# A change to a kernel

A Trainium2 kernel in Tile for eight cores. Each change is traced through the code before it is run; then its result is given, and at the end why.

## The inputs

From the reference program:

~~~python
kernel_name = 'mk_macaron_d2_jaxref_r8_792da3'
~~~

The reference program's inputs, by name, type and shape, before any split over the cores:

~~~text
L0_attn_x: bfloat16 [1, 2048, 128]
L0_attn_wq: bfloat16 [128, 128]
L0_attn_wk: bfloat16 [128, 128]
L0_attn_wv: bfloat16 [128, 128]
L0_attn_wo: bfloat16 [128, 128]
L0_attn_bo: bfloat16 [128]
L0_ffn_Wr: bfloat16 [8, 128]
L0_ffn_W1: bfloat16 [8, 128, 512]
L0_ffn_b1: bfloat16 [8, 512]
L0_ffn_Wo: bfloat16 [512, 128]
L0_ffn_bo: bfloat16 [128]
L0_ffn_gamma: bfloat16 [128]
L0_ffn_beta: bfloat16 [128]
L1_attn_W: bfloat16 [384, 128]
L1_attn_b: bfloat16 [384]
L1_ffn_W1: bfloat16 [512, 128]
L1_ffn_b1: bfloat16 [512]
L1_ffn_W2: bfloat16 [128, 512]
L1_ffn_b2: bfloat16 [128]
~~~

## The kernel

This version passes the check below.

~~~python
import concourse.bass as bass
import concourse.tile as tile
from concourse import mybir
from concourse.kernels.custom_comms.mesh import (
    tile_mesh_allgather_device,
    tile_mesh_alltoall_device,
)
F32 = mybir.dt.float32
F16 = mybir.dt.float16
BF16 = mybir.dt.bfloat16
AX = mybir.AxisListType.X
OP = mybir.AluOpType
ACT = mybir.ActivationFunctionType
GROUPS = [list(range(8))]
D = 128
SCALE = 8.0**-0.5
BIG = -1.0e30
def input_shard_spec():
    col8 = (None, ("core_a", "core_b", "hbm"))
    return {"L0_attn_wq": col8, "L0_attn_wk": col8, "L0_attn_wv": col8}
def kernel(tc: tile.TileContext, ins: dict, outs: list) -> None:
    nc = tc.nc
    out = outs[0]
    pid = nc.sync.partition_id()
    from contextlib import ExitStack
    es = ExitStack()
    with es:
        const = es.enter_context(tc.sbuf_pool(name="const", bufs=1))
        work = es.enter_context(tc.sbuf_pool(name="work", bufs=2))
        ppool = es.enter_context(tc.sbuf_pool(name="ppool", bufs=8))
        ps_s = es.enter_context(tc.psum_pool(name="ps_s", bufs=3))
        ps_t = es.enter_context(tc.psum_pool(name="ps_t", bufs=3))
        ps_c = es.enter_context(tc.psum_pool(name="ps_c", bufs=1))
        ps_m = es.enter_context(tc.psum_pool(name="ps_m", bufs=1))
        xb = const.tile([128, 2, D], BF16, name="xb")
        xsrc = ins["L0_attn_x"][0].rearrange("(k r p) d -> r p k d", k=2, r=8, p=128)
        nc.sync.dma_start(out=xb[:], in_=xsrc[bass.ds(pid, 1)].rearrange("o p k d -> p (o k) d"))
        w1 = const.tile([128, 8, 512], BF16, name="w1")
        w1src = ins["L0_ffn_W1"][:].rearrange("e h i -> h e i")
        for q in range(4):
            eng = nc.sync if q % 2 == 0 else nc.scalar
            eng.dma_start(out=w1[:, 2 * q : 2 * q + 2, :], in_=w1src[:, 2 * q : 2 * q + 2, :])
        wr = const.tile([8, D], BF16, name="wr")
        nc.scalar.dma_start(out=wr[:], in_=ins["L0_ffn_Wr"][:, :])
        b1e = const.tile([8, 512], BF16, name="b1e")
        nc.scalar.dma_start(out=b1e[:], in_=ins["L0_ffn_b1"][:, :])
        woe = const.tile([128, 4, D], BF16, name="woe")
        nc.sync.dma_start(out=woe[:], in_=ins["L0_ffn_Wo"][:].rearrange("(b f) d -> f b d", f=128))
        rows = const.tile([1, 4 * D + 512], BF16, name="rows")
        nc.scalar.dma_start(out=rows[:, 0:D], in_=ins["L0_ffn_bo"][:].unsqueeze(0))
        nc.scalar.dma_start(out=rows[:, D : 2 * D], in_=ins["L0_attn_bo"][:].unsqueeze(0))
        nc.scalar.dma_start(out=rows[:, 2 * D : 3 * D], in_=ins["L1_ffn_b2"][:].unsqueeze(0))
        nc.scalar.dma_start(out=rows[:, 3 * D : 3 * D + 512], in_=ins["L1_ffn_b1"][:].unsqueeze(0))
        gb = const.tile([1, 2 * D], BF16, name="gb")
        nc.sync.dma_start(out=gb[:, 0:D], in_=ins["L0_ffn_gamma"][:].unsqueeze(0))
        nc.sync.dma_start(out=gb[:, D : 2 * D], in_=ins["L0_ffn_beta"][:].unsqueeze(0))
        wqkv = const.tile([128, 3, 16], BF16, name="wqkv")
        nc.sync.dma_start(out=wqkv[:, 0, :], in_=ins["L0_attn_wq"][:, :])
        nc.sync.dma_start(out=wqkv[:, 1, :], in_=ins["L0_attn_wk"][:, :])
        nc.sync.dma_start(out=wqkv[:, 2, :], in_=ins["L0_attn_wv"][:, :])
        wo = const.tile([128, D], BF16, name="wo")
        nc.sync.dma_start(out=wo[:], in_=ins["L0_attn_wo"][:, :])
        w3 = const.tile([16, 3, D], BF16, name="w3")
        w3src = ins["L1_attn_W"][:].rearrange("(i r o) c -> r o i c", i=3, r=8, o=16)
        nc.sync.dma_start(out=w3[:], in_=w3src[bass.ds(pid, 1)].rearrange("u o i c -> (u o) i c"))
        b3 = const.tile([16, 3], BF16, name="b3")
        b3src = ins["L1_attn_b"][:].rearrange("(i r o) -> r o i", i=3, r=8, o=16)
        nc.sync.dma_start(
            out=b3[:], in_=b3src[bass.ds(pid, 1)].rearrange("u o i -> (u o) i"),
            allow_slow_non_contiguous=True,
        )
        f1 = const.tile([128, 4, D], BF16, name="f1")
        nc.scalar.dma_start(out=f1[:], in_=ins["L1_ffn_W1"][:].rearrange("(b f) c -> f b c", f=128))
        f2 = const.tile([128, 512], BF16, name="f2")
        nc.scalar.dma_start(out=f2[:], in_=ins["L1_ffn_W2"][:, :])
        idb = const.tile([128, 128], BF16, name="idb")
        nc.gpsimd.memset(idb[:], 0.0)
        nc.gpsimd.affine_select(
            out=idb[:], in_=idb[:], compare_op=OP.not_equal, fill=1.0, base=0,
            pattern=[[-1, 128]], channel_multiplier=1,
        )
        id16 = const.tile([128, 128], F16, name="id16")
        nc.gpsimd.tensor_copy(out=id16[:], in_=idb[:])
        mask_ts = const.tile([128, 128], BF16, name="mask_ts")
        nc.gpsimd.memset(mask_ts[:], 0.0)
        nc.gpsimd.affine_select(
            out=mask_ts[:], in_=mask_ts[:], compare_op=OP.is_ge, fill=BIG, base=0,
            pattern=[[-1, 128]], channel_multiplier=1,
        )
        mask_st = const.tile([128, 128], BF16, name="mask_st")
        nc.gpsimd.memset(mask_st[:], 0.0)
        nc.gpsimd.affine_select(
            out=mask_st[:], in_=mask_st[:], compare_op=OP.is_ge, fill=BIG, base=0,
            pattern=[[1, 128]], channel_multiplier=-1,
        )
        ones = const.tile([128, 512], BF16, name="ones")
        nc.vector.memset(ones[:], 1.0)
        onesf = const.tile([128, 128], F32, name="onesf")
        nc.vector.memset(onesf[:], 1.0)
        floor8 = const.tile([128, 8], F32, name="floor8")
        nc.vector.memset(floor8[:], -3.0e38)
        mhalf = const.tile([128, 2], F32, name="mhalf")
        nc.vector.memset(mhalf[:], -0.5)
        x = const.tile([128, 2, D], F32, name="x")
        nc.vector.tensor_copy(out=x[:], in_=xb[:])
        def psum_m(name):
            return ps_m.tile([128, 512], F32, name=name, tag="m")
        def rstd_of(mv, n, eps):
            ve = work.tile([128, n], F32, name="ve", tag=f"ve{n}")
            nc.gpsimd.tensor_scalar(
                out=ve[:], in0=mv[:, :, 1], scalar1=eps, scalar2=None, op0=OP.add
            )
            rs = work.tile([128, n], F32, name="rs", tag=f"rs{n}")
            nc.gpsimd.tensor_tensor(out=rs[:], in0=ve[:], in1=mhalf[:, 0:n], op=OP.pow)
            return rs
        def stats(srcs, eps):
            n = len(srcs)
            st = work.tile([128, n, 6], F32, name="st", tag=f"st{n}")
            mv = work.tile([128, n, 2], F32, name="mv", tag=f"mv{n}")
            for i, s in enumerate(srcs):
                nc.vector.bn_stats(out=st[:, i, :], in_=s)
                nc.vector.bn_aggr(out=mv[:, i, :], in_=st[:, i, :])
            return mv, rstd_of(mv, n, eps)
        def layernorm16(ks):
            mv, rs = stats([x[:, k, :] for k in ks], 1e-5)
            xn = work.tile([128, len(ks), D], F16, name="xn", tag=f"xn{len(ks)}")
            for i, k in enumerate(ks):
                nc.vector.tensor_scalar(
                    out=xn[:, i, :], in0=x[:, k, :], scalar1=mv[:, i, 0:1],
                    scalar2=rs[:, i : i + 1], op0=OP.subtract, op1=OP.mult,
                )
            return xn
        def transpose16(xn, n):
            pt = ps_m.tile([128, n, 128], F16, name="pt", tag="m")
            for i in range(n):
                nc.tensor.transpose(pt[:, i, :], xn[:, i, :], id16[:])
            xt = work.tile([128, n, 128], F16, name="xt", tag=f"xt{n}")
            nc.vector.tensor_copy(out=xt[:], in_=pt[:])
            return xt
        pg = psum_m("pg")
        nc.tensor.matmul(pg[:, 0 : 2 * D], lhsT=ones[0:1, 0:128], rhs=gb[:], start=True, stop=True)
        gbB = const.tile([128, 2, D], F32, name="gbB")
        nc.vector.tensor_scalar(
            out=gbB[:], in0=pg[:, 0 : 2 * D].rearrange("p (a d) -> p a d", a=2),
            scalar1=0.5, scalar2=None, op0=OP.mult,
        )
        pw = ps_m.tile([128, 8], BF16, name="pw", tag="m")
        nc.tensor.transpose(pw[:], wr[:], idb[0:8, 0:8])
        wrT = const.tile([128, 8], BF16, name="wrT")
        nc.vector.tensor_copy(out=wrT[:], in_=pw[:])
        def moe(ks):
            n = len(ks)
            xn = layernorm16(ks)
            xt = transpose16(xn, n)
            pl = ps_m.tile([128, n, 8], F32, name="pl", tag="m")
            for i in range(n):
                nc.tensor.matmul(pl[:, i, :], lhsT=xt[:, i, :], rhs=wrT[:], start=True, stop=True)
            mask = work.tile([128, n, 8], F16, name="mask", tag=f"mask{n}")
            for i in range(n):
                pm = work.tile([128, 9], F32, name="pm")
                nc.gpsimd.memset(pm[:, 0:1], -3.0e38)
                nc.vector.tensor_tensor_scan(
                    out=pm[:, 1:9], data0=pl[:, i, :], data1=floor8[:], initial=-3.0e38,
                    op0=OP.max, op1=OP.max,
                )
                ge = work.tile([128, 9], F32, name="ge")
                nc.vector.tensor_scalar(
                    out=ge[:], in0=pm[:], scalar1=pm[:, 8:9], scalar2=None, op0=OP.is_ge
                )
                nc.vector.tensor_tensor(
                    out=mask[:, i, :], in0=ge[:, 1:9], in1=ge[:, 0:8], op=OP.subtract
                )
            pmt = ps_m.tile([8, n, 128], F16, name="pmt", tag="m")
            for i in range(n):
                nc.tensor.transpose(pmt[:, i, :], mask[:, i, :], id16[:])
            mT = work.tile([8, n, 128], F16, name="mT", tag=f"mT{n}")
            nc.scalar.copy(out=mT[:], in_=pmt[:])
            xm = work.tile([128, 8, n, 128], F16, name="xm", tag=f"xm{n}")
            for i in range(n):
                dg = work.tile([128, 8, 128], F16, name="dg")
                for e in range(8):
                    eng = nc.vector if e % 2 == 0 else nc.gpsimd
                    eng.tensor_scalar(
                        out=dg[:, e, :], in0=id16[:], scalar1=mask[:, i, e : e + 1],
                        scalar2=1.0, op0=OP.mult, op1=OP.mult,
                    )
                for half in range(2):
                    px = ps_t.tile([128, 512], F32, name="px", tag="t")
                    nc.tensor.matmul(
                        px[:], lhsT=xn[:, i, :],
                        rhs=dg[:, 4 * half : 4 * half + 4, :], start=True, stop=True,
                    )
                    dst = xm[:, 4 * half : 4 * half + 4, i, :]
                    src = px[:].rearrange("p (e t) -> p e t", e=4)
                    if half == 0:
                        nc.vector.tensor_copy(out=dst, in_=src)
                    else:
                        nc.scalar.copy(out=dst, in_=src)
            g = work.tile([128, 4, n, 128], F16, name="g", tag=f"g{n}")
            for f in range(0, 4):
                ph = ps_s.tile([128, n, 128], F32, name="ph", tag="s")
                for e in range(8):
                    nc.tensor.matmul(
                        ph[:], lhsT=w1[:, e, 128 * f : 128 * f + 128], rhs=xm[:, e, :, :],
                        start=e == 0, stop=False,
                    )
                nc.tensor.matmul(
                    ph[:], lhsT=b1e[:, 128 * f : 128 * f + 128], rhs=mT[:], start=False, stop=True
                )
                nc.scalar.activation(out=g[:, f, :, :], in_=ph[:], func=ACT.Gelu)
            py = ps_m.tile([128, n, D], F32, name="py", tag="m")
            for i in range(n):
                for f in range(4):
                    nc.tensor.matmul(
                        py[:, i, :], lhsT=g[:, f, i, :], rhs=woe[:, f, :], start=f == 0, stop=False
                    )
                nc.tensor.matmul(
                    py[:, i, :], lhsT=ones[0:1, 0:128], rhs=rows[:, 0:D], start=False, stop=False
                )
                nc.tensor.matmul(py[:, i, :], lhsT=xt[:, i, :], rhs=id16[:], start=False, stop=True)
            mv, rs = stats([py[:, i, :] for i in range(n)], 1e-12)
            for i, k in enumerate(ks):
                xbeta = work.tile([128, D], F32, name="xbeta")
                nc.gpsimd.tensor_tensor(out=xbeta[:], in0=x[:, k, :], in1=gbB[:, 1, :], op=OP.add)
                yg = work.tile([128, D], F32, name="yg")
                nc.vector.scalar_tensor_tensor(
                    out=yg[:], in0=py[:, i, :], scalar=mv[:, i, 0:1], in1=gbB[:, 0, :],
                    op0=OP.subtract, op1=OP.mult,
                )
                nc.vector.scalar_tensor_tensor(
                    out=x[:, k, :], in0=yg[:], scalar=rs[:, i : i + 1], in1=xbeta[:],
                    op0=OP.mult, op1=OP.add,
                )
        w1q = const.tile([128, 512], F16, name="w1q")
        w2q = const.tile([128, 4, D], F16, name="w2q")
        def quantize(src_flat, dst, name):
            s = work.tile([128, 1], F32, name="qs")
            nc.vector.tensor_reduce(out=s[:], in_=src_flat, axis=AX, op=OP.add, apply_absolute_value=True)
            pq = psum_m("pq")
            nc.tensor.matmul(pq[:, 0:1], lhsT=onesf[:], rhs=s[:], start=True, stop=True)
            thr = work.tile([128, 2], F32, name="thr")
            nc.vector.tensor_scalar(
                out=thr[:, 0:1], in0=pq[:, 0:1], scalar1=0.5 / 65536, scalar2=0.5e-5, op0=OP.mult, op1=OP.add
            )
            nc.vector.tensor_scalar(
                out=thr[:, 1:2], in0=thr[:, 0:1], scalar1=-1.0, scalar2=None, op0=OP.mult
            )
            lo = work.tile([128, 512], F16, name="qlo")
            nc.vector.tensor_scalar(out=lo[:], in0=src_flat, scalar1=thr[:, 1:2], scalar2=None, op0=OP.is_lt)
            qt = work.tile([128, 512], F16, name="qt")
            nc.vector.scalar_tensor_tensor(
                out=qt[:], in0=src_flat, scalar=thr[:, 0:1], in1=lo[:], op0=OP.is_gt, op1=OP.subtract
            )
            pt = ps_m.tile([128, 4, 128], F16, name="pqt", tag="m")
            for b in range(4):
                nc.tensor.transpose(pt[:, b, :], qt[:, 128 * b : 128 * b + 128], id16[:])
            nc.vector.tensor_copy(out=dst, in_=pt[:])
        def ffn(ks):
            n = len(ks)
            xn = layernorm16(ks)
            xt = transpose16(xn, n)
            h = work.tile([128, 4, n, 128], F16, name="h", tag=f"h{n}")
            for i in range(n):
                ph = ps_m.tile([128, 4, 128], F32, name="pf", tag="m")
                for f in range(4):
                    nc.tensor.matmul(
                        ph[:, f, :], lhsT=w1q[:, 128 * f : 128 * f + 128], rhs=xt[:, i, :], start=True, stop=False
                    )
                    nc.tensor.matmul(
                        ph[:, f, :], lhsT=rows[:, 3 * D + 128 * f : 3 * D + 128 * f + 128],
                        rhs=ones[0:1, 0:128], start=False, stop=True,
                    )
                nc.scalar.activation(out=h[:, :, i, :], in_=ph[:], func=ACT.Relu)
                po = ps_m.tile([128, D], F32, name="po", tag="m")
                for f in range(4):
                    nc.tensor.matmul(po[:], lhsT=h[:, f, i, :], rhs=w2q[:, f, :], start=f == 0, stop=False)
                nc.tensor.matmul(
                    po[:], lhsT=ones[0:1, 0:128], rhs=rows[:, 2 * D : 3 * D], start=False, stop=True
                )
                k = ks[i]
                nc.vector.scalar_tensor_tensor(
                    out=x[:, k, :], in0=po[:], scalar=0.5, in1=x[:, k, :], op0=OP.mult, op1=OP.add
                )
        class Attn:
            pass
        def make_attn(idx):
            a = Attn()
            a.idx = idx
            a.wq = const.tile([128, 128], BF16, name=f"wq{idx}")
            a.wk = const.tile([128, 128], BF16, name=f"wk{idx}")
            a.wv = const.tile([128, 16], BF16, name=f"wv{idx}")
            a.kb = const.tile([128, 1], F32, name=f"kb{idx}")
            a.qb = const.tile([128, 1], F32, name=f"qb{idx}")
            nc.gpsimd.memset(a.wq[:], 0.0)
            nc.gpsimd.memset(a.wk[:], 0.0)
            a.mneg = [const.tile([128, 128], F16, name=f"mneg{idx}_{j}") for j in range(16)]
            for j in range(16):
                nc.gpsimd.memset(a.mneg[j][:], 0.0)
            nc.gpsimd.memset(a.kb[:], 1.0)
            nc.gpsimd.affine_select(
                out=a.kb[:], in_=a.kb[:], compare_op=OP.is_equal, fill=0.0, base=-72,
                pattern=[[0, 1]], channel_multiplier=1,
            )
            t2 = const.tile([128, 1], F32, name=f"kbt{idx}")
            nc.gpsimd.memset(t2[:], 1.0)
            nc.gpsimd.affine_select(
                out=t2[:], in_=t2[:], compare_op=OP.is_equal, fill=0.0, base=-104,
                pattern=[[0, 1]], channel_multiplier=1,
            )
            nc.gpsimd.tensor_tensor(out=a.kb[:], in0=a.kb[:], in1=t2[:], op=OP.add)
            if idx == 0:
                nc.gpsimd.tensor_copy(
                    out=wview(a.wq), in_=wqkv[:, 0, :].rearrange("p (h d) -> p h d", h=2).unsqueeze(1).broadcast_to([128, 2, 2, 8])
                )
                nc.gpsimd.tensor_copy(
                    out=wview(a.wk), in_=wqkv[:, 1, :].rearrange("p (h d) -> p h d", h=2).unsqueeze(1).broadcast_to([128, 2, 2, 8])
                )
                nc.gpsimd.tensor_copy(out=a.wv[:], in_=wqkv[:, 2, :])
                a.bvB = None
            else:
                p3 = ps_m.tile([128, 3, 16], BF16, name="p3", tag="m")
                for i in range(3):
                    nc.tensor.transpose(p3[:, i, :], w3[:, i, :], idb[0:16, 0:16])
                for i, w in ((0, a.wq), (1, a.wk)):
                    nc.vector.tensor_copy(
                        out=wview(w), in_=p3[:, i, :].rearrange("p (h d) -> p h d", h=2).unsqueeze(1).broadcast_to([128, 2, 2, 8])
                    )
                nc.vector.tensor_copy(out=a.wv[:], in_=p3[:, 2, :])
                sel = const.tile([16, 128], BF16, name="sel")
                nc.gpsimd.memset(sel[:], 0.0)
                nc.gpsimd.tensor_copy(
                    out=wview(sel),
                    in_=idb[0:16, 0:16].rearrange("p (h d) -> p h d", h=2).unsqueeze(1).broadcast_to([16, 2, 2, 8]),
                )
                pb = psum_m("pb")
                nc.tensor.matmul(pb[:, 0:2], lhsT=sel[:], rhs=b3[:, 0:2], start=True, stop=True)
                nc.vector.tensor_copy(out=a.qb[:], in_=pb[:, 0:1])
                nc.vector.scalar_tensor_tensor(
                    out=a.kb[:], in0=pb[:, 1:2], scalar=SCALE, in1=a.kb[:], op0=OP.mult, op1=OP.add
                )
                dv = const.tile([16, 16], F32, name="dv")
                nc.vector.tensor_scalar(
                    out=dv[:], in0=idb[0:16, 0:16], scalar1=b3[:, 2:3], scalar2=None, op0=OP.mult
                )
                pv = psum_m("pvb")
                nc.tensor.matmul(pv[:, 0:16], lhsT=onesf[0:16, :], rhs=dv[:], start=True, stop=True)
                a.bvB = const.tile([128, 16], F32, name="bvB")
                nc.vector.tensor_copy(out=a.bvB[:], in_=pv[:, 0:16])
            a.k = [const.tile([128, 512], F16, name=f"k{idx}_{t}") for t in range(4)]
            a.qs = [const.tile([64, 512], F16, name=f"qs{idx}_{t}") for t in range(4)]
            a.qt = [const.tile([128, 512], F16, name=f"qt{idx}_{t}") for t in range(4)]
            a.v = [const.tile([128, 4, 2, 9], F16, name=f"v{idx}_{t}") for t in range(4)]
            for t in range(4):
                nc.gpsimd.memset(a.v[t][:], 1.0)
            a.xall = [const.tile([128, 8, 128], F16, name=f"xall{idx}_{k}") for k in range(2)]
            a.send = [const.tile([128, 8, 16], F16, name=f"send{idx}_{k}") for k in range(2)]
            a.recv = [const.tile([128, 8, 16], F16, name=f"recv{idx}_{k}") for k in range(2)]
            return a
        def wview(w):
            return w[:].rearrange("p (c h z) -> p c h z", c=2, h=2)[:, :, :, 0:8]
        def gather(a, k):
            xn = layernorm16([k])
            xt = transpose16(xn, 1)
            tile_mesh_allgather_device(
                tc, a.xall[k][:], xt[:, 0, :], "R p f -> S p R f", replica_groups=GROUPS
            )
        def project(a, T):
            xa = a.xall[T // 2][:, 4 * (T % 2) : 4 * (T % 2) + 4, :]
            pk = ps_m.tile([128, 512], F32, name="pk", tag="m")
            nc.tensor.matmul(pk[:], lhsT=a.wk[:], rhs=xa, start=True, stop=True)
            nc.scalar.activation(
                out=a.k[T][:], in_=pk[:], func=ACT.Identity, scale=SCALE, bias=a.kb[:, 0:1]
            )
            pq = ps_m.tile([128, 512], F32, name="pqq", tag="m")
            nc.tensor.matmul(pq[:], lhsT=a.wq[:], rhs=xa, start=True, stop=True)
            if a.bvB is None:
                nc.scalar.copy(out=a.qs[T][:], in_=pq[0:64, :])
            else:
                nc.scalar.activation(
                    out=a.qs[T][:], in_=pq[0:64, :], func=ACT.Identity, bias=a.qb[0:64, 0:1]
                )
            pv = ps_m.tile([128, 4, 2, 8], F32, name="pvv", tag="m")
            for b in range(4):
                nc.tensor.matmul(
                    pv[:, b, :, :], lhsT=xa[:, b, :], rhs=a.wv[:], start=True, stop=True
                )
            if a.bvB is None:
                nc.vector.tensor_copy(out=a.v[T][:, :, :, 0:8], in_=pv[:])
            else:
                nc.vector.tensor_tensor(
                    out=a.v[T][:, :, :, 0:8], in0=pv[:],
                    in1=a.bvB[:].rearrange("p (h d) -> p h d", h=2).unsqueeze(1).broadcast_to([128, 4, 2, 8]),
                    op=OP.add,
                )
        def maxes(a, T):
            for i in range(4):
                j = 4 * T + i
                nch = T + 1
                part = work.tile([128, 2, 4], F32, name="part")
                mdst = a.mneg[j][:].rearrange("p (g z) -> p g z", g=4)[:, 2:4, 8]
                for c in range(nch):
                    w = 512 if c < T else 128 * (i + 1)
                    for h in range(2):
                        p = ps_s.tile([128, 512], F32, name="psS", tag="s")
                        diag = c == T
                        nc.tensor.matmul(
                            p[:, 0:w], lhsT=a.qs[T][32 * h : 32 * h + 32, 128 * i : 128 * i + 128],
                            rhs=a.k[c][32 * h : 32 * h + 32, 0:w], start=True, stop=True,
                        )
                        if diag:
                            nc.tensor.matmul(
                                p[:, 128 * i : 128 * i + 128], lhsT=idb[:], rhs=mask_ts[:],
                                start=False, stop=True, skip_group_check=True,
                            )
                        if nch == 1:
                            nc.vector.tensor_reduce(
                                out=mdst[:, h : h + 1], in_=p[:, 0:w], axis=AX, op=OP.max, negate=True
                            )
                        else:
                            nc.vector.tensor_reduce(
                                out=part[:, h, c : c + 1], in_=p[:, 0:w], axis=AX, op=OP.max
                            )
                if nch > 1:
                    nc.vector.tensor_reduce(
                        out=mdst, in_=part[:, :, 0:nch], axis=AX, op=OP.max, negate=True
                    )
            xa = a.xall[T // 2][:, 4 * (T % 2) : 4 * (T % 2) + 4, :]
            pq = ps_m.tile([128, 512], F32, name="pq2", tag="m")
            nc.tensor.matmul(pq[:], lhsT=a.wq[:], rhs=xa, start=True, stop=True)
            for i in range(4):
                nc.tensor.matmul(
                    pq[:, 128 * i : 128 * i + 128], lhsT=a.mneg[4 * T + i][:], rhs=id16[:],
                    start=False, stop=True, skip_group_check=True,
                )
            if a.bvB is None:
                nc.scalar.copy(out=a.qt[T][64:128, :], in_=pq[64:128, :])
            else:
                nc.scalar.activation(
                    out=a.qt[T][64:128, :], in_=pq[64:128, :], func=ACT.Identity, bias=a.qb[64:128, 0:1]
                )
        zero16 = const.tile([128, 128], F16, name="zero16")
        nc.vector.memset(zero16[:], 0.0)
        def exps(a, T):
            ctx = ps_c.tile([128, 4, 2, 9], F32, name="ctx", tag="c")
            nc.tensor.matmul(
                ctx[:].rearrange("p a b c -> p (a b c)"), lhsT=zero16[:], rhs=ones[:, 0:72],
                start=True, stop=True, skip_group_check=True,
            )
            for b in range(4 * T + 4):
                i0 = max(0, b - 4 * T)
                off = 128 * i0
                for h in range(2):
                    lo = 64 + 32 * h
                    p = ps_t.tile([128, 512], F32, name="psT", tag="t")
                    diag = b >= 4 * T
                    nc.tensor.matmul(
                        p[:, off:512],
                        lhsT=a.k[b // 4][lo : lo + 32, 128 * (b % 4) : 128 * (b % 4) + 128],
                        rhs=a.qt[T][lo : lo + 32, off:512], start=True, stop=True,
                    )
                    if diag:
                        nc.tensor.matmul(
                            p[:, off : off + 128], lhsT=idb[:], rhs=mask_st[:],
                            start=False, stop=True, skip_group_check=True,
                        )
                    pt = ppool.tile([128, 512], F16, name="pexp", tag="pexp")
                    nc.scalar.activation(out=pt[:, off:512], in_=p[:, off:512], func=ACT.Exp)
                    for i in range(i0, 4):
                        nc.tensor.matmul(
                            ctx[:, i, h, :], lhsT=pt[:, 128 * i : 128 * i + 128],
                            rhs=a.v[b // 4][:, b % 4, h, :], start=False, stop=True,
                            skip_group_check=True,
                        )
            rc = work.tile([128, 4, 2], F32, name="rc")
            nc.vector.reciprocal(out=rc[:], in_=ctx[:, :, :, 8])
            dst = a.send[T // 2][:, 4 * (T % 2) : 4 * (T % 2) + 4, :].rearrange("p r (h d) -> p r h d", h=2)
            nc.vector.tensor_tensor(
                out=dst, in0=ctx[:, :, :, 0:8], in1=rc[:].unsqueeze(3).broadcast_to([128, 4, 2, 8]), op=OP.mult
            )
        def back(a, k):
            tile_mesh_alltoall_device(tc, a.recv[k][:], a.send[k][:], replica_groups=GROUPS)
            if a.idx == 0:
                ct = transpose16(a.recv[k][:].rearrange("p r c -> p (r c)").unsqueeze(1), 1)
                po = psum_m("pao")
                nc.tensor.matmul(po[:, 0:D], lhsT=ct[:, 0, :], rhs=wo[:], start=True, stop=False)
                nc.tensor.matmul(
                    po[:, 0:D], lhsT=ones[0:1, 0:128], rhs=rows[:, D : 2 * D], start=False, stop=True
                )
                nc.vector.tensor_tensor(out=x[:, k, :], in0=x[:, k, :], in1=po[:, 0:D], op=OP.add)
            else:
                nc.vector.tensor_tensor(
                    out=x[:, k, :], in0=x[:, k, :],
                    in1=a.recv[k][:].rearrange("p r c -> p (r c)"), op=OP.add,
                )
        a0 = make_attn(0)
        moe([0, 1])
        gather(a0, 0)
        gather(a0, 1)
        a1 = make_attn(1)
        quantize(f1[:].rearrange("p b c -> p (b c)"), w1q[:].rearrange("p (b f) -> p b f", b=4), "f1")
        quantize(f2[:], w2q[:], "f2")
        def mid(k):
            back(a0, k)
            moe([k])
            ffn([k])
            gather(a1, k)
        project(a0, 0)
        project(a0, 1)
        maxes(a0, 0)
        maxes(a0, 1)
        exps(a0, 0)
        project(a0, 2)
        project(a0, 3)
        maxes(a0, 2)
        exps(a0, 1)
        mid(0)
        maxes(a0, 3)
        exps(a0, 2)
        exps(a0, 3)
        project(a1, 0)
        project(a1, 1)
        mid(1)
        maxes(a1, 0)
        maxes(a1, 1)
        exps(a1, 0)
        exps(a1, 1)
        back(a1, 0)
        ffn([0])
        project(a1, 2)
        project(a1, 3)
        maxes(a1, 2)
        exps(a1, 2)
        maxes(a1, 3)
        exps(a1, 3)
        back(a1, 1)
        ffn([1])
        xo = const.tile([128, 2, D], BF16, name="xo")
        nc.vector.tensor_copy(out=xo[:], in_=x[:])
        xg = const.tile([128, 8, 2 * D], BF16, name="xg")
        tile_mesh_allgather_device(
            tc, xg[:], xo[:].rearrange("p k d -> p (k d)"), "R p f -> S p R f", replica_groups=GROUPS
        )
        osrc = out[0].rearrange("(k r p) d -> p r k d", k=2, r=8, p=128)
        xgv = xg[:].rearrange("p r (k d) -> p r k d", k=2)
        for k in range(2):
            eng = nc.sync if k == 0 else nc.scalar
            eng.dma_start(out=osrc[:, :, k, :], in_=xgv[:, :, k, :])
~~~

## The check

Each version is built for the chip and then run in the instruction-level simulator with its race detector on. The run must end, and the outputs must be finite and agree with the reference within bounds. A version can fail by a data race, a semaphore race, a deadlock, NaN or inf, wrong values, a read of memory that it has not written, or a refusal by the build. The simulator fills memory that was never written with NaN and refuses most reads of bytes that still belong to an earlier tile. Tile gives a tile its slot at its first write; tiles of one tag take their slots in the order in which the code first writes them, while other ready work may be reordered; a deadlock over slots is found when the kernel is built.

## Change 1, to the kernel above

~~~diff
--- before.py
+++ after.py
@@ -31,7 +31,7 @@
         ps_s = es.enter_context(tc.psum_pool(name="ps_s", bufs=3))
         ps_t = es.enter_context(tc.psum_pool(name="ps_t", bufs=3))
         ps_c = es.enter_context(tc.psum_pool(name="ps_c", bufs=1))
-        ps_m = es.enter_context(tc.psum_pool(name="ps_m", bufs=1))
+        ps_m = ps_s
         xb = const.tile([128, 2, D], BF16, name="xb")
         xsrc = ins["L0_attn_x"][0].rearrange("(k r p) d -> r p k d", k=2, r=8, p=128)
         nc.sync.dma_start(out=xb[:], in_=xsrc[bass.ds(pid, 1)].rearrange("o p k d -> p (o k) d"))
@@ -81,17 +81,11 @@
         )
         id16 = const.tile([128, 128], F16, name="id16")
         nc.gpsimd.tensor_copy(out=id16[:], in_=idb[:])
-        mask_ts = const.tile([128, 128], BF16, name="mask_ts")
+        mask_ts = const.tile([128, 512], BF16, name="mask_ts")
         nc.gpsimd.memset(mask_ts[:], 0.0)
         nc.gpsimd.affine_select(
-            out=mask_ts[:], in_=mask_ts[:], compare_op=OP.is_ge, fill=BIG, base=0,
+            out=mask_ts[:, 384:512], in_=mask_ts[:, 384:512], compare_op=OP.is_ge, fill=BIG, base=0,
             pattern=[[-1, 128]], channel_multiplier=1,
-        )
-        mask_st = const.tile([128, 128], BF16, name="mask_st")
-        nc.gpsimd.memset(mask_st[:], 0.0)
-        nc.gpsimd.affine_select(
-            out=mask_st[:], in_=mask_st[:], compare_op=OP.is_ge, fill=BIG, base=0,
-            pattern=[[1, 128]], channel_multiplier=-1,
         )
         ones = const.tile([128, 512], BF16, name="ones")
         nc.vector.memset(ones[:], 1.0)
@@ -104,7 +98,7 @@
         x = const.tile([128, 2, D], F32, name="x")
         nc.vector.tensor_copy(out=x[:], in_=xb[:])
         def psum_m(name):
-            return ps_m.tile([128, 512], F32, name=name, tag="m")
+            return ps_m.tile([128, 512], F32, name=name, tag="s")
         def rstd_of(mv, n, eps):
             ve = work.tile([128, n], F32, name="ve", tag=f"ve{n}")
             nc.gpsimd.tensor_scalar(
@@ -131,7 +125,7 @@
                 )
             return xn
         def transpose16(xn, n):
-            pt = ps_m.tile([128, n, 128], F16, name="pt", tag="m")
+            pt = ps_m.tile([128, n, 128], F16, name="pt", tag="s")
             for i in range(n):
                 nc.tensor.transpose(pt[:, i, :], xn[:, i, :], id16[:])
             xt = work.tile([128, n, 128], F16, name="xt", tag=f"xt{n}")
@@ -144,7 +138,7 @@
             out=gbB[:], in0=pg[:, 0 : 2 * D].rearrange("p (a d) -> p a d", a=2),
             scalar1=0.5, scalar2=None, op0=OP.mult,
         )
-        pw = ps_m.tile([128, 8], BF16, name="pw", tag="m")
+        pw = ps_m.tile([128, 8], BF16, name="pw", tag="s")
         nc.tensor.transpose(pw[:], wr[:], idb[0:8, 0:8])
         wrT = const.tile([128, 8], BF16, name="wrT")
         nc.vector.tensor_copy(out=wrT[:], in_=pw[:])
@@ -152,7 +146,7 @@
             n = len(ks)
             xn = layernorm16(ks)
             xt = transpose16(xn, n)
-            pl = ps_m.tile([128, n, 8], F32, name="pl", tag="m")
+            pl = ps_m.tile([128, n, 8], F32, name="pl", tag="s")
             for i in range(n):
                 nc.tensor.matmul(pl[:, i, :], lhsT=xt[:, i, :], rhs=wrT[:], start=True, stop=True)
             mask = work.tile([128, n, 8], F16, name="mask", tag=f"mask{n}")
@@ -170,7 +164,7 @@
                 nc.vector.tensor_tensor(
                     out=mask[:, i, :], in0=ge[:, 1:9], in1=ge[:, 0:8], op=OP.subtract
                 )
-            pmt = ps_m.tile([8, n, 128], F16, name="pmt", tag="m")
+            pmt = ps_m.tile([8, n, 128], F16, name="pmt", tag="s")
             for i in range(n):
                 nc.tensor.transpose(pmt[:, i, :], mask[:, i, :], id16[:])
             mT = work.tile([8, n, 128], F16, name="mT", tag=f"mT{n}")
@@ -208,7 +202,7 @@
                     ph[:], lhsT=b1e[:, 128 * f : 128 * f + 128], rhs=mT[:], start=False, stop=True
                 )
                 nc.scalar.activation(out=g[:, f, :, :], in_=ph[:], func=ACT.Gelu)
-            py = ps_m.tile([128, n, D], F32, name="py", tag="m")
+            py = ps_m.tile([128, n, D], F32, name="py", tag="s")
             for i in range(n):
                 for f in range(4):
                     nc.tensor.matmul(
@@ -251,7 +245,7 @@
             nc.vector.scalar_tensor_tensor(
                 out=qt[:], in0=src_flat, scalar=thr[:, 0:1], in1=lo[:], op0=OP.is_gt, op1=OP.subtract
             )
-            pt = ps_m.tile([128, 4, 128], F16, name="pqt", tag="m")
+            pt = ps_m.tile([128, 4, 128], F16, name="pqt", tag="s")
             for b in range(4):
                 nc.tensor.transpose(pt[:, b, :], qt[:, 128 * b : 128 * b + 128], id16[:])
             nc.vector.tensor_copy(out=dst, in_=pt[:])
@@ -261,7 +255,7 @@
             xt = transpose16(xn, n)
             h = work.tile([128, 4, n, 128], F16, name="h", tag=f"h{n}")
             for i in range(n):
-                ph = ps_m.tile([128, 4, 128], F32, name="pf", tag="m")
+                ph = ps_m.tile([128, 4, 128], F32, name="pf", tag="s")
                 for f in range(4):
                     nc.tensor.matmul(
                         ph[:, f, :], lhsT=w1q[:, 128 * f : 128 * f + 128], rhs=xt[:, i, :], start=True, stop=False
@@ -271,7 +265,7 @@
                         rhs=ones[0:1, 0:128], start=False, stop=True,
                     )
                 nc.scalar.activation(out=h[:, :, i, :], in_=ph[:], func=ACT.Relu)
-                po = ps_m.tile([128, D], F32, name="po", tag="m")
+                po = ps_m.tile([128, D], F32, name="po", tag="s")
                 for f in range(4):
                     nc.tensor.matmul(po[:], lhsT=h[:, f, i, :], rhs=w2q[:, f, :], start=f == 0, stop=False)
                 nc.tensor.matmul(
@@ -283,6 +277,8 @@
                 )
         class Attn:
             pass
+        mneg = const.tile([128, 8, 128], F16, name="mneg")
+        nc.vector.memset(mneg[:], 0.0)
         def make_attn(idx):
             a = Attn()
             a.idx = idx
@@ -293,44 +289,41 @@
             a.qb = const.tile([128, 1], F32, name=f"qb{idx}")
             nc.gpsimd.memset(a.wq[:], 0.0)
             nc.gpsimd.memset(a.wk[:], 0.0)
-            a.mneg = [const.tile([128, 128], F16, name=f"mneg{idx}_{j}") for j in range(16)]
-            for j in range(16):
-                nc.gpsimd.memset(a.mneg[j][:], 0.0)
             nc.gpsimd.memset(a.kb[:], 1.0)
             nc.gpsimd.affine_select(
-                out=a.kb[:], in_=a.kb[:], compare_op=OP.is_equal, fill=0.0, base=-72,
+                out=a.kb[:], in_=a.kb[:], compare_op=OP.is_equal, fill=0.0, base=-8,
                 pattern=[[0, 1]], channel_multiplier=1,
             )
             t2 = const.tile([128, 1], F32, name=f"kbt{idx}")
             nc.gpsimd.memset(t2[:], 1.0)
             nc.gpsimd.affine_select(
-                out=t2[:], in_=t2[:], compare_op=OP.is_equal, fill=0.0, base=-104,
+                out=t2[:], in_=t2[:], compare_op=OP.is_equal, fill=0.0, base=-72,
                 pattern=[[0, 1]], channel_multiplier=1,
             )
             nc.gpsimd.tensor_tensor(out=a.kb[:], in0=a.kb[:], in1=t2[:], op=OP.add)
             if idx == 0:
                 nc.gpsimd.tensor_copy(
-                    out=wview(a.wq), in_=wqkv[:, 0, :].rearrange("p (h d) -> p h d", h=2).unsqueeze(1).broadcast_to([128, 2, 2, 8])
+                    out=wview(a.wq), in_=wqkv[:, 0, :].rearrange("p (h d) -> p h d", h=2)
                 )
                 nc.gpsimd.tensor_copy(
-                    out=wview(a.wk), in_=wqkv[:, 1, :].rearrange("p (h d) -> p h d", h=2).unsqueeze(1).broadcast_to([128, 2, 2, 8])
+                    out=wview(a.wk), in_=wqkv[:, 1, :].rearrange("p (h d) -> p h d", h=2)
                 )
                 nc.gpsimd.tensor_copy(out=a.wv[:], in_=wqkv[:, 2, :])
                 a.bvB = None
             else:
-                p3 = ps_m.tile([128, 3, 16], BF16, name="p3", tag="m")
+                p3 = ps_m.tile([128, 3, 16], BF16, name="p3", tag="s")
                 for i in range(3):
                     nc.tensor.transpose(p3[:, i, :], w3[:, i, :], idb[0:16, 0:16])
                 for i, w in ((0, a.wq), (1, a.wk)):
                     nc.vector.tensor_copy(
-                        out=wview(w), in_=p3[:, i, :].rearrange("p (h d) -> p h d", h=2).unsqueeze(1).broadcast_to([128, 2, 2, 8])
+                        out=wview(w), in_=p3[:, i, :].rearrange("p (h d) -> p h d", h=2)
                     )
                 nc.vector.tensor_copy(out=a.wv[:], in_=p3[:, 2, :])
                 sel = const.tile([16, 128], BF16, name="sel")
                 nc.gpsimd.memset(sel[:], 0.0)
                 nc.gpsimd.tensor_copy(
                     out=wview(sel),
-                    in_=idb[0:16, 0:16].rearrange("p (h d) -> p h d", h=2).unsqueeze(1).broadcast_to([16, 2, 2, 8]),
+                    in_=idb[0:16, 0:16].rearrange("p (h d) -> p h d", h=2),
                 )
                 pb = psum_m("pb")
                 nc.tensor.matmul(pb[:, 0:2], lhsT=sel[:], rhs=b3[:, 0:2], start=True, stop=True)
@@ -347,7 +340,7 @@
                 a.bvB = const.tile([128, 16], F32, name="bvB")
                 nc.vector.tensor_copy(out=a.bvB[:], in_=pv[:, 0:16])
             a.k = [const.tile([128, 512], F16, name=f"k{idx}_{t}") for t in range(4)]
-            a.qs = [const.tile([64, 512], F16, name=f"qs{idx}_{t}") for t in range(4)]
+            a.qs = [const.tile([128, 512], F16, name=f"qs{idx}_{t}") for t in range(4)]
             a.qt = [const.tile([128, 512], F16, name=f"qt{idx}_{t}") for t in range(4)]
             a.v = [const.tile([128, 4, 2, 9], F16, name=f"v{idx}_{t}") for t in range(4)]
             for t in range(4):
@@ -357,7 +350,7 @@
             a.recv = [const.tile([128, 8, 16], F16, name=f"recv{idx}_{k}") for k in range(2)]
             return a
         def wview(w):
-            return w[:].rearrange("p (c h z) -> p c h z", c=2, h=2)[:, :, :, 0:8]
+            return w[:].rearrange("p (h z) -> p h z", h=2)[:, :, 0:8]
         def gather(a, k):
             xn = layernorm16([k])
             xt = transpose16(xn, 1)
@@ -366,20 +359,20 @@
             )
         def project(a, T):
             xa = a.xall[T // 2][:, 4 * (T % 2) : 4 * (T % 2) + 4, :]
-            pk = ps_m.tile([128, 512], F32, name="pk", tag="m")
+            pk = ps_m.tile([128, 512], F32, name="pk", tag="s")
             nc.tensor.matmul(pk[:], lhsT=a.wk[:], rhs=xa, start=True, stop=True)
             nc.scalar.activation(
                 out=a.k[T][:], in_=pk[:], func=ACT.Identity, scale=SCALE, bias=a.kb[:, 0:1]
             )
-            pq = ps_m.tile([128, 512], F32, name="pqq", tag="m")
+            pq = ps_m.tile([128, 512], F32, name="pqq", tag="s")
             nc.tensor.matmul(pq[:], lhsT=a.wq[:], rhs=xa, start=True, stop=True)
             if a.bvB is None:
-                nc.scalar.copy(out=a.qs[T][:], in_=pq[0:64, :])
+                nc.scalar.copy(out=a.qs[T][:], in_=pq[:])
             else:
                 nc.scalar.activation(
-                    out=a.qs[T][:], in_=pq[0:64, :], func=ACT.Identity, bias=a.qb[0:64, 0:1]
-                )
-            pv = ps_m.tile([128, 4, 2, 8], F32, name="pvv", tag="m")
+                    out=a.qs[T][:], in_=pq[:], func=ACT.Identity, bias=a.qb[:, 0:1]
+                )
+            pv = ps_m.tile([128, 4, 2, 8], F32, name="pvv", tag="s")
             for b in range(4):
                 nc.tensor.matmul(
                     pv[:, b, :, :], lhsT=xa[:, b, :], rhs=a.wv[:], start=True, stop=True
@@ -396,86 +389,89 @@
             for i in range(4):
                 j = 4 * T + i
                 nch = T + 1
-                part = work.tile([128, 2, 4], F32, name="part")
-                mdst = a.mneg[j][:].rearrange("p (g z) -> p g z", g=4)[:, 2:4, 8]
+                part = work.tile([128, 2, 4], F32, name="part", bufs=4)
+                mdst = mneg[:, j % 8, :].rearrange("p (g z) -> p g z", g=2)[:, :, 8]
                 for c in range(nch):
                     w = 512 if c < T else 128 * (i + 1)
                     for h in range(2):
                         p = ps_s.tile([128, 512], F32, name="psS", tag="s")
-                        diag = c == T
                         nc.tensor.matmul(
-                            p[:, 0:w], lhsT=a.qs[T][32 * h : 32 * h + 32, 128 * i : 128 * i + 128],
-                            rhs=a.k[c][32 * h : 32 * h + 32, 0:w], start=True, stop=True,
+                            p[:, 0:w], lhsT=a.qs[T][64 * h : 64 * h + 64, 128 * i : 128 * i + 128],
+                            rhs=a.k[c][64 * h : 64 * h + 64, 0:w], start=True, stop=True,
                         )
-                        if diag:
-                            nc.tensor.matmul(
-                                p[:, 128 * i : 128 * i + 128], lhsT=idb[:], rhs=mask_ts[:],
-                                start=False, stop=True, skip_group_check=True,
-                            )
-                        if nch == 1:
-                            nc.vector.tensor_reduce(
-                                out=mdst[:, h : h + 1], in_=p[:, 0:w], axis=AX, op=OP.max, negate=True
+                        if c == T:
+                            junk = work.tile([128, 512], BF16, name="junk")
+                            nc.vector.tensor_tensor_reduce(
+                                out=junk[:, 0:w], in0=p[:, 0:w], in1=mask_ts[:, 512 - w : 512], scale=1.0,
+                                scalar=-3.0e38, op0=OP.add, op1=OP.max, accum_out=part[:, h, c : c + 1],
                             )
                         else:
                             nc.vector.tensor_reduce(
                                 out=part[:, h, c : c + 1], in_=p[:, 0:w], axis=AX, op=OP.max
                             )
-                if nch > 1:
-                    nc.vector.tensor_reduce(
-                        out=mdst, in_=part[:, :, 0:nch], axis=AX, op=OP.max, negate=True
-                    )
+                nc.vector.tensor_reduce(
+                    out=mdst, in_=part[:, :, 0:nch], axis=AX, op=OP.max, negate=True
+                )
             xa = a.xall[T // 2][:, 4 * (T % 2) : 4 * (T % 2) + 4, :]
-            pq = ps_m.tile([128, 512], F32, name="pq2", tag="m")
+            pq = ps_m.tile([128, 512], F32, name="pq2", tag="s")
             nc.tensor.matmul(pq[:], lhsT=a.wq[:], rhs=xa, start=True, stop=True)
             for i in range(4):
                 nc.tensor.matmul(
-                    pq[:, 128 * i : 128 * i + 128], lhsT=a.mneg[4 * T + i][:], rhs=id16[:],
+                    pq[:, 128 * i : 128 * i + 128], lhsT=mneg[:, (4 * T + i) % 8, :], rhs=id16[:],
                     start=False, stop=True, skip_group_check=True,
                 )
             if a.bvB is None:
-                nc.scalar.copy(out=a.qt[T][64:128, :], in_=pq[64:128, :])
+                nc.scalar.copy(out=a.qt[T][:], in_=pq[:])
             else:
                 nc.scalar.activation(
-                    out=a.qt[T][64:128, :], in_=pq[64:128, :], func=ACT.Identity, bias=a.qb[64:128, 0:1]
+                    out=a.qt[T][:], in_=pq[:], func=ACT.Identity, bias=a.qb[:, 0:1]
                 )
         zero16 = const.tile([128, 128], F16, name="zero16")
         nc.vector.memset(zero16[:], 0.0)
         def exps(a, T):
-            ctx = ps_c.tile([128, 4, 2, 9], F32, name="ctx", tag="c")
-            nc.tensor.matmul(
-                ctx[:].rearrange("p a b c -> p (a b c)"), lhsT=zero16[:], rhs=ones[:, 0:72],
-                start=True, stop=True, skip_group_check=True,
-            )
+            ctx = ps_c.tile([128, 2, 512], F32, name="ctx", tag="c")
+            for u in range(2):
+                nc.tensor.matmul(
+                    ctx[:, u, 0:72], lhsT=zero16[64 * u : 64 * u + 64, :], rhs=ones[64 * u : 64 * u + 64, 0:72],
+                    start=True, stop=True, skip_group_check=True,
+                )
+            cv = ctx[:, :, 0:72].rearrange("p u (i h d) -> p u i h d", i=4, h=2)
             for b in range(4 * T + 4):
                 i0 = max(0, b - 4 * T)
                 off = 128 * i0
+                pts = []
                 for h in range(2):
-                    lo = 64 + 32 * h
+                    lo = 64 * h
                     p = ps_t.tile([128, 512], F32, name="psT", tag="t")
-                    diag = b >= 4 * T
                     nc.tensor.matmul(
                         p[:, off:512],
-                        lhsT=a.k[b // 4][lo : lo + 32, 128 * (b % 4) : 128 * (b % 4) + 128],
-                        rhs=a.qt[T][lo : lo + 32, off:512], start=True, stop=True,
-                    )
-                    if diag:
-                        nc.tensor.matmul(
-                            p[:, off : off + 128], lhsT=idb[:], rhs=mask_st[:],
-                            start=False, stop=True, skip_group_check=True,
-                        )
+                        lhsT=a.k[b // 4][lo : lo + 64, 128 * (b % 4) : 128 * (b % 4) + 128],
+                        rhs=a.qt[T][lo : lo + 64, off:512], start=True, stop=True,
+                    )
                     pt = ppool.tile([128, 512], F16, name="pexp", tag="pexp")
                     nc.scalar.activation(out=pt[:, off:512], in_=p[:, off:512], func=ACT.Exp)
-                    for i in range(i0, 4):
-                        nc.tensor.matmul(
-                            ctx[:, i, h, :], lhsT=pt[:, 128 * i : 128 * i + 128],
-                            rhs=a.v[b // 4][:, b % 4, h, :], start=False, stop=True,
-                            skip_group_check=True,
+                    if b >= 4 * T:
+                        nc.gpsimd.affine_select(
+                            out=pt[:, off : off + 128], in_=pt[:, off : off + 128], compare_op=OP.is_ge,
+                            fill=0.0, base=0, pattern=[[1, 128]], channel_multiplier=-1,
                         )
+                    pts.append(pt)
+                for i in range(i0, 4):
+                    for h in range(2):
+                        for u in range(2):
+                            nc.tensor.matmul(
+                                cv[:, u, i, h, :], lhsT=pts[h][64 * u : 64 * u + 64, 128 * i : 128 * i + 128],
+                                rhs=a.v[b // 4][64 * u : 64 * u + 64, b % 4, h, :], start=False, stop=True,
+                                skip_group_check=True,
+                            )
+            c0 = work.tile([128, 4, 2, 9], F32, name="c0")
+            nc.vector.tensor_copy(out=c0[:], in_=cv[:, 0])
+            nc.vector.tensor_tensor(out=c0[:], in0=c0[:], in1=cv[:, 1], op=OP.add)
             rc = work.tile([128, 4, 2], F32, name="rc")
-            nc.vector.reciprocal(out=rc[:], in_=ctx[:, :, :, 8])
+            nc.vector.reciprocal(out=rc[:], in_=c0[:, :, :, 8])
             dst = a.send[T // 2][:, 4 * (T % 2) : 4 * (T % 2) + 4, :].rearrange("p r (h d) -> p r h d", h=2)
             nc.vector.tensor_tensor(
-                out=dst, in0=ctx[:, :, :, 0:8], in1=rc[:].unsqueeze(3).broadcast_to([128, 4, 2, 8]), op=OP.mult
+                out=dst, in0=c0[:, :, :, 0:8], in1=rc[:].unsqueeze(3).broadcast_to([128, 4, 2, 8]), op=OP.mult
             )
         def back(a, k):
             tile_mesh_alltoall_device(tc, a.recv[k][:], a.send[k][:], replica_groups=GROUPS)
@@ -496,39 +492,39 @@
         moe([0, 1])
         gather(a0, 0)
         gather(a0, 1)
-        a1 = make_attn(1)
-        quantize(f1[:].rearrange("p b c -> p (b c)"), w1q[:].rearrange("p (b f) -> p b f", b=4), "f1")
-        quantize(f2[:], w2q[:], "f2")
         def mid(k):
             back(a0, k)
             moe([k])
             ffn([k])
             gather(a1, k)
         project(a0, 0)
+        maxes(a0, 0)
         project(a0, 1)
-        maxes(a0, 0)
+        exps(a0, 0)
         maxes(a0, 1)
-        exps(a0, 0)
         project(a0, 2)
         project(a0, 3)
+        exps(a0, 1)
+        quantize(f1[:].rearrange("p b c -> p (b c)"), w1q[:].rearrange("p (b f) -> p b f", b=4), "f1")
+        quantize(f2[:], w2q[:], "f2")
+        a1 = make_attn(1)
         maxes(a0, 2)
-        exps(a0, 1)
+        exps(a0, 2)
         mid(0)
         maxes(a0, 3)
-        exps(a0, 2)
+        project(a1, 0)
         exps(a0, 3)
-        project(a1, 0)
+        maxes(a1, 0)
         project(a1, 1)
         mid(1)
-        maxes(a1, 0)
+        exps(a1, 0)
         maxes(a1, 1)
-        exps(a1, 0)
+        project(a1, 2)
+        project(a1, 3)
         exps(a1, 1)
+        maxes(a1, 2)
         back(a1, 0)
         ffn([0])
-        project(a1, 2)
-        project(a1, 3)
-        maxes(a1, 2)
         exps(a1, 2)
         maxes(a1, 3)
         exps(a1, 3)
~~~

### Trace

**Step 1. Hunks in order.**
- `ps_m = ps_s`: the one-bank pool goes, and every former tag "m" tile becomes tag "s" with three slots.
- `mask_ts` widens to [128, 512], with the triangle in 384:512; `mask_st` goes.
- One `mneg` [128, 8, 128] F16 replaces 32 tiles and is indexed `j % 8`.
- `kb` ones move from partitions 72 and 104 to 8 and 72.
- `wview` becomes two groups of 64, with no duplicated copy. `qs` becomes 128 partitions, and `qt` is written in full.
- `maxes`: K=64 operands, `tensor_tensor_reduce` with the mask on the diagonal, `part` with `bufs=4`, new `junk`.
- `exps`: `ctx` [128, 2, 512] F32, mask by `affine_select` after Exp, context matmuls split into two row halves `u`, new `c0`.
- The call order at the end is rearranged.

**Step 2. PSUM space.** `ps_s` has 3 slots of at most 2 KiB, so 3 banks. `ps_t` has 3. `ctx` takes 2 x 512 x 4 = 4096 bytes, so 2 banks, one buffer. The sum is 3 + 3 + 2 = 8, exactly what exists. The largest old "m" tile is [128, 512] F32 = 2 KiB, so slot size is unchanged. SBUF shrinks: 32 x 256 = 8192 bytes of `mneg` become 2048, against about 0.75 KiB more of `mask_ts`, 2 KiB of `junk` and some `c0`; `mask_st` is gone.

**Step 3. Can tag "s" deadlock?** A cycle needs an "s" tile whose release waits on a later "s" tile. In `project`, `pk`, `pq` and `pv` are each drained by one following read. In `moe`, `pl` is released by the scans, `pmt` by the `mT` copy, each `ph` by its Gelu, and `py` by reads needing only `work` tiles and the const tile `gbB`. `ffn` drains `pf` by Relu before `po`. In `maxes` each `p` is drained by its reduction, and `pq2` comes after all 8(T+1) of them. In `exps`, `ctx` stays open while `psT` tiles cycle in "t", each released by one Exp; `pts` holds two of eight `pexp` slots. No backward wait exists, so this closes.

**Step 4. Layout of q and k.** `wview(a.wq)` fills columns 0:8 and 64:72; the rest is zero from memset. For `a0`, k rows are 0..7 for head 0 and 64..71 for head 1, row 8 = 0 + 1 from `kb` (`base=-8`), row 72 = 1 (`base=-72`), the rest 0. `qs` row 8 is 0, so the max matmul over rows 64h:64h+64 gives only q·k. For `a1`, `sel` is zero at columns 8 and 72, so `pb` adds 0 there and `kb` keeps its 1; `qb` is likewise 0 there. Row starts 0 and 64 are legal 32-aligned positions.

**Step 5. Maxima.** T=0, i=0: w=128, `mask_ts[:, 384:512]`, all triangle. i=3: w=512, columns 0:384 are zeros and 384:512 the triangle, aligned with the diagonal block. T=3, c=1: w=512, plain reduce. The triangle keeps p - col >= 0, so row t sees s <= t. `junk` holds about -1e30, finite in BF16. One input is PSUM, the other SBUF, within the one-PSUM-input limit stated in the Trainium skill's "PSUM — Partial Sum Buffer" page; the maximum lands in F32 `part`. Every `part[:, h, c]` for c < T+1 is written before the final reduce. `mdst` hits columns 8 and 72, matching the k rows that hold 1. The Trainium skill does not say whether this reduction form is accepted with a BF16 `out`; that remains a small risk.

**Step 6. Reuse of `mneg`.** `maxes(a0, 2)` overwrites entries 0..3 last read by `pq2` of `maxes(a0, 0)`; `maxes(a1, 0)` overwrites 0..3 after `maxes(a0, 2)`. Both pairs stand in program order on one tile, so Tile adds the WAR wait. Other columns stay zero from the single memset. In `pq2`, the first matmul with `start=True` covers the whole bank, and the four later ones accumulate -max into rows 8 and 72.

**Step 7. Masking after Exp.** Could unmasked entries overflow? The diagonal block now computes exp(score - causal max) for s > t, which may exceed 1. F16 inf needs a difference above about 11. Even then `affine_select` with `fill=0.0` selects and does not multiply, so nothing reaches `ctx`. The predicate col - p >= 0 keeps t >= s, correct. For b = 4T+2, off = 256, Exp writes 256:512, select covers 256:384, and the matmuls read i = 2, 3 only; unwritten columns are never read. The input scale is not printed; an inf on the way stays a slight possibility.

**Step 8. Row tiles into PSUM.** The halves u=0 and u=1 are different row tiles and may overlap. Do they share a bank? `ctx[:, u, 0:72]` starts at byte 2048u, so each has its own bank. The PSUM page's prohibition concerns different row tiles on the same bank, so it is avoided. The two score matmuls of h=0 and h=1 write separate `psT` slots. Slot reuse waits for the Exp that reads the slot.

**Step 9. Accumulation bits.** Each zero matmul with `start=True` clears only its own bank and sets columns 0:72 over all 128 partitions. Later `start=False` matmuls add on 9-column pieces. K=64 in both operands: `pts[h][64u:64u+64, ...]` and `a.v[...][64u:64u+64, ...]` start on the same partition. The sum of halves is the full contraction. `c0` copies bank 0, then adds bank 1 with one PSUM input. Column 8 of `v` is 1, so `c0[..., 8]` is the denominator, and it is positive because the element at the causal max survives.

**Step 10. Call order.** `exps(a0, 0)` follows `maxes(a0, 0)`. `exps(a0, 1)` needs `k` 0, 1 and `qt` 1: present. `mid(0)` needs `send[0]` (exps 0, 1), the quantized weights and `a1`: all earlier. `project(a1, 0)` follows the gather in `mid(0)`. `mid(1)` follows `exps(a0, 3)`. `project(a1, 2)` follows the gather in `mid(1)`. `back(a1, 0)` follows `exps(a1, 1)`; `exps(a1, 2)` follows `project(a1, 2)` and `maxes(a1, 2)`. Collective order is unchanged on all cores.

**Step 11. Weighing.** No fault was met. Remaining risks are the unseen acceptance of `tensor_tensor_reduce` and `bufs=4` on a tile, then an F16 inf before the select. The riskiest new access is the pair of row-tiled context matmuls; `ctx = ps_c.tile([128, 2, 512], ...)` closes it by giving each half its own bank. The forecast is a pass.

Verdict before the run: it passes the check (chance of passing: 82 in 100).

### Result

The version produced NaN or inf.

~~~text
concourse.bass_interp.WorkerFailure: Worker process crashed during simulation: 3 (exit code 1)
Worker 3 raised bass_rust.NonfiniteError: pexp_497 has 1 nonfinite elements, 0.006103515625%
~~~

## Trying a fix

Step 7 met this overflow. One element is 0.006103515625% of 16384, a 128 by 128 diagonal block: on worker 3 the F16 `pexp_497` became infinite before `affine_select` could replace it. The repair must mask in PSUM before Exp, so `mask_st` returns.

~~~diff
--- before.py
+++ after.py
@@ -88,4 +88,10 @@
             pattern=[[-1, 128]], channel_multiplier=1,
         )
+        mask_st = const.tile([128, 128], BF16, name="mask_st")
+        nc.gpsimd.memset(mask_st[:], 0.0)
+        nc.gpsimd.affine_select(
+            out=mask_st[:], in_=mask_st[:], compare_op=OP.is_ge, fill=BIG, base=0,
+            pattern=[[1, 128]], channel_multiplier=-1,
+        )
         ones = const.tile([128, 512], BF16, name="ones")
         nc.vector.memset(ones[:], 1.0)
@@ -449,11 +455,11 @@
                         rhs=a.qt[T][lo : lo + 64, off:512], start=True, stop=True,
                     )
+                    if b >= 4 * T:
+                        nc.tensor.matmul(
+                            p[:, off : off + 128], lhsT=idb[:], rhs=mask_st[:],
+                            start=False, stop=True, skip_group_check=True,
+                        )
                     pt = ppool.tile([128, 512], F16, name="pexp", tag="pexp")
                     nc.scalar.activation(out=pt[:, off:512], in_=p[:, off:512], func=ACT.Exp)
-                    if b >= 4 * T:
-                        nc.gpsimd.affine_select(
-                            out=pt[:, off : off + 128], in_=pt[:, off : off + 128], compare_op=OP.is_ge,
-                            fill=0.0, base=0, pattern=[[1, 128]], channel_multiplier=-1,
-                        )
                     pts.append(pt)
                 for i in range(i0, 4):
~~~

With `BIG` added, future keys give exp 0, and causal keys stay near or below 1 because `qt` carries minus their maximum. The mask matmul adds to columns that the score matmul has just written in the same `psT` tile, as in the passing kernel. `mask_st` costs 256 bytes per partition, and PSUM stays at 8 banks. Later code, such as the split context sums, may still hide a fault, but none is seen. Chance of passing: 88 in 100.

The patched version passed the check.

The pass confirms, in the simulator and not on a chip, that masking before Exp cures the fault. The patch gives up the change's mask after Exp: `mask_st` and its `idb` matmul on diagonal blocks return. "The repair must mask in PSUM before Exp" is too strong: a finite clamp of `p` before Exp, with the select kept, would also bound the arguments. No other Exp writes F16.

## Why change 1 failed

The deciding rule comes from the check and the message: a nonfinite value on the way can fail, even if it is later overwritten. Before the change, the `mask_st` matmul added `BIG` to the elements with s > t, which the causal maximum does not cover, so Exp sent them to 0. No run on a chip is shown; by the failing code, the select replaces the element with 0.0 before any matmul reads it.

The trace in hindsight. Step 7 went wrong. It derived the right overflow, then closed it with "`affine_select` with `fill=0.0` selects and does not multiply, so nothing reaches `ctx`". That settles the output value, but not the check. Step 7 left "a slight possibility" because the input scale is not printed. Yet the removed `mask_st` matmul stood before Exp, and `mask_ts` excludes s > t from the maximum, so the printed code shows that the bound on these arguments was deleted while `pt` stayed F16.

Step 11 then said "No fault was met" and ranked builder acceptance of `tensor_tensor_reduce` and `bufs=4` above the inf. The patched version keeps both and passes, so those risks were empty. The separate banks of step 8 and the maxima in step 5 hold, and the repair does not touch them.

To carry over. When a causal mask moves from before Exp to after it, check whether the subtracted maximum still covers every element Exp writes, and whether the output dtype can hold the uncovered ones. A later select does not excuse an intermediate inf under this check.
